# Linear attention in the second layer: where the inverse key norm enters the per-feature sum, and the semaphore waits around k_inv, kv and the sum matmuls

A Trainium2 kernel in raw Bass, reviewed for correctness before it was run.

## The reference

~~~python
import numpy as np
import jax
import jax.numpy as jnp
def _softmax(x, axis=-1):
    return jax.nn.softmax(x, axis=axis)
def _gelu(x):
    return jax.nn.gelu(x, approximate=True)
def _silu(x):
    return jax.nn.silu(x)
def _sigmoid(x):
    return jax.nn.sigmoid(x)
def _layernorm(x, axis=-1, eps=1e-05):
    m = jnp.mean(x, axis=axis, keepdims=True)
    v = jnp.var(x, axis=axis, keepdims=True)
    return (x - m) / jnp.sqrt(v + eps)
def _scatter_add(tgt, idx, src, axis=0):
    return tgt.at[idx].add(src)
def _segment_sum(src, seg, n):
    return jax.ops.segment_sum(src, seg, n)
kernel_name = 'mk_seq_preln_d2_jaxref_r8_526a00'
def setup_inputs(seed: int=0):
    np.random.seed(seed)
    _w = jnp.asarray
    def _L0_attn_setup():
        import jax, jax.numpy as jnp
        import numpy as np
        B, S, HID = (1, 512, 256)
        NH, NKV, D = (16, 4, 128)
        QPG = NH // NKV
        GROUP = (QPG + 2) * D
        TOTAL = NKV * GROUP
        key = jax.random.key(seed)
        k0, k1, k2 = jax.random.split(key, 3)
        x = jax.random.normal(k0, (B, S, HID), dtype=jnp.float32)
        weight_qkv = jax.random.normal(k1, (TOTAL, HID), dtype=jnp.float32) * 0.02
        weight_proj = jax.random.normal(k2, (HID, NH * D), dtype=jnp.float32) * 0.02
        return {'x': x, 'weight_qkv': weight_qkv, 'weight_proj': weight_proj}
    _L0_attn_in = _L0_attn_setup()
    def _L0_ffn_setup():
        import jax, jax.numpy as jnp
        import numpy as np
        LN_EPS = 1e-05
        Q_EPS = 1e-05
        def ternary_quantize(w):
            scale = jnp.mean(jnp.abs(w))
            return jnp.clip(jnp.round(w / (scale + Q_EPS)), -1.0, 1.0)
        def layernorm(x, gamma, beta):
            mu = jnp.mean(x, axis=-1, keepdims=True)
            var = jnp.mean(jnp.square(x - mu), axis=-1, keepdims=True)
            return (x - mu) * jax.lax.rsqrt(var + LN_EPS) * gamma + beta
        key = jax.random.key(seed)
        k_x, k_w = jax.random.split(key)
        B, S, D_IN, D_OUT = (4, 256, 256, 256)
        x = jax.random.normal(k_x, (B, S, D_IN), dtype=jnp.float32)
        std = np.sqrt(2.0 / D_OUT).astype(np.float32)
        weight = jax.random.normal(k_w, (D_OUT, D_IN), dtype=jnp.float32) * std
        bias = jnp.zeros((D_OUT,), dtype=jnp.float32)
        ln_gamma = jnp.ones((D_IN,), dtype=jnp.float32)
        ln_beta = jnp.zeros((D_IN,), dtype=jnp.float32)
        return {'x': x, 'weight': weight, 'bias': bias, 'ln_gamma': ln_gamma, 'ln_beta': ln_beta}
    _L0_ffn_in = _L0_ffn_setup()
    def _L1_attn_setup():
        import jax, jax.numpy as jnp
        import numpy as np
        ROPE_THETA = 10000.0
        def rope(t, rot_dim):
            S = t.shape[-2]
            half = rot_dim // 2
            inv_freq = 1.0 / ROPE_THETA ** (jnp.arange(0, rot_dim, 2, dtype=jnp.float32) / rot_dim)
            freqs = jnp.arange(S, dtype=jnp.float32)[:, None] * inv_freq[None, :]
            freqs = jnp.repeat(freqs, 2, axis=-1)
            cos, sin = (jnp.cos(freqs), jnp.sin(freqs))
            t_rot, t_pass = (t[..., :rot_dim], t[..., rot_dim:])
            x = t_rot.reshape(*t_rot.shape[:-1], half, 2)
            rh = jnp.stack([-x[..., 1], x[..., 0]], axis=-1).reshape(t_rot.shape)
            t_rot = t_rot * cos + rh * sin
            return jnp.concatenate([t_rot, t_pass], axis=-1)
        def feature_map(x):
            norm = jnp.sqrt(jnp.sum(x * x, axis=-1, keepdims=True))
            return x / jnp.maximum(norm, 1e-12)
        key = jax.random.key(seed)
        kx, kwi, kwo = jax.random.split(key, 3)
        B, S, D = (8, 512, 256)
        scale = 0.02
        return {'X': jax.random.normal(kx, (B, S, D), dtype=jnp.float32), 'W_in': jax.random.normal(kwi, (3 * D, D), dtype=jnp.float32) * scale, 'b_in': jnp.zeros((3 * D,), dtype=jnp.float32), 'W_out': jax.random.normal(kwo, (D, D), dtype=jnp.float32) * scale, 'b_out': jnp.zeros((D,), dtype=jnp.float32)}
    _L1_attn_in = _L1_attn_setup()
    def _L1_ffn_setup():
        import jax, jax.numpy as jnp
        import numpy as np
        DIM = 256
        HID = 704
        ZERO_POINT = 128.0
        def _qlinear(x, wq, scale):
            W = (wq.astype(jnp.float32) - ZERO_POINT) * scale[:, None]
            return jnp.einsum('bsd,hd->bsh', x, W)
        key = jax.random.key(seed)
        ks = jax.random.split(key, 7)
        B, S = (4, 256)
        sg = jax.random.uniform(ks[1], (HID,)) * (0.02 / np.sqrt(DIM)) + 0.0001
        su = jax.random.uniform(ks[3], (HID,)) * (0.02 / np.sqrt(DIM)) + 0.0001
        sd = jax.random.uniform(ks[5], (DIM,)) * (0.02 / np.sqrt(HID)) + 0.0001
        return {'x': jax.random.normal(ks[0], (B, S, DIM), dtype=jnp.float32), 'wq_gate': jax.random.randint(ks[2], (HID, DIM), 0, 32, dtype=jnp.int32), 's_gate': sg, 'wq_up': jax.random.randint(ks[4], (HID, DIM), 0, 32, dtype=jnp.int32), 's_up': su, 'wq_down': jax.random.randint(ks[6], (DIM, HID), 0, 32, dtype=jnp.int32), 's_down': sd}
    _L1_ffn_in = _L1_ffn_setup()
    _d = {'L0_attn_x': _L0_attn_in['x'], 'L0_attn_weight_qkv': _L0_attn_in['weight_qkv'], 'L0_attn_weight_proj': _L0_attn_in['weight_proj'], 'L0_ffn_weight': _L0_ffn_in['weight'], 'L0_ffn_bias': _L0_ffn_in['bias'], 'L0_ffn_ln_gamma': _L0_ffn_in['ln_gamma'], 'L0_ffn_ln_beta': _L0_ffn_in['ln_beta'], 'L1_attn_W_in': _L1_attn_in['W_in'], 'L1_attn_b_in': _L1_attn_in['b_in'], 'L1_attn_W_out': _L1_attn_in['W_out'], 'L1_attn_b_out': _L1_attn_in['b_out'], 'L1_ffn_wq_gate': _L1_ffn_in['wq_gate'], 'L1_ffn_s_gate': _L1_ffn_in['s_gate'], 'L1_ffn_wq_up': _L1_ffn_in['wq_up'], 'L1_ffn_s_up': _L1_ffn_in['s_up'], 'L1_ffn_wq_down': _L1_ffn_in['wq_down'], 'L1_ffn_s_down': _L1_ffn_in['s_down']}
    _x0 = _d['L0_attn_x']
    _d['L0_attn_x'] = jax.random.normal(jax.random.fold_in(jax.random.key(seed), 1), (8, 256, 256), dtype=_x0.dtype)
    del _x0
    return _d
def reference(L0_attn_x, L0_attn_weight_qkv, L0_attn_weight_proj, L0_ffn_weight, L0_ffn_bias, L0_ffn_ln_gamma, L0_ffn_ln_beta, L1_attn_W_in, L1_attn_b_in, L1_attn_W_out, L1_attn_b_out, L1_ffn_wq_gate, L1_ffn_s_gate, L1_ffn_wq_up, L1_ffn_s_up, L1_ffn_wq_down, L1_ffn_s_down):
    def _L0_attn_ref(x, weight_qkv, weight_proj):
        import jax, jax.numpy as jnp
        import numpy as np
        B, S, HID = (1, 512, 256)
        NH, NKV, D = (16, 4, 128)
        QPG = NH // NKV
        GROUP = (QPG + 2) * D
        TOTAL = NKV * GROUP
        b, s, _ = x.shape
        qkv = jnp.einsum('bsh,ph->bsp', x, weight_qkv).reshape(b, s, NKV, GROUP)
        q = qkv[..., :QPG * D].reshape(b, s, NKV, QPG, D)
        k = qkv[..., QPG * D:(QPG + 1) * D]
        v = qkv[..., (QPG + 1) * D:]
        scale = 1.0 / jnp.sqrt(jnp.float32(D))
        scores = jnp.einsum('bsgqd,btgd->bgqst', q, k) * scale
        causal = jnp.tril(jnp.ones((s, s), dtype=bool))
        scores = jnp.where(causal, scores, jnp.finfo(scores.dtype).min)
        attn = jax.nn.softmax(scores, axis=-1)
        out = jnp.einsum('bgqst,btgd->bsgqd', attn, v)
        out = out.reshape(b, s, NH * D)
        return jnp.einsum('bse,he->bsh', out, weight_proj)
    def _L0_ffn_ref(x, weight, bias, ln_gamma, ln_beta):
        import jax, jax.numpy as jnp
        import numpy as np
        LN_EPS = 1e-05
        Q_EPS = 1e-05
        def ternary_quantize(w):
            scale = jnp.mean(jnp.abs(w))
            return jnp.clip(jnp.round(w / (scale + Q_EPS)), -1.0, 1.0)
        def layernorm(x, gamma, beta):
            mu = jnp.mean(x, axis=-1, keepdims=True)
            var = jnp.mean(jnp.square(x - mu), axis=-1, keepdims=True)
            return (x - mu) * jax.lax.rsqrt(var + LN_EPS) * gamma + beta
        xn = layernorm(x, ln_gamma, ln_beta)
        w_q = ternary_quantize(weight)
        return jnp.einsum('bsi,oi->bso', xn, w_q) + bias
    def _L1_attn_ref(X, W_in, b_in, W_out, b_out):
        import jax, jax.numpy as jnp
        import numpy as np
        ROPE_THETA = 10000.0
        def rope(t, rot_dim):
            S = t.shape[-2]
            half = rot_dim // 2
            inv_freq = 1.0 / ROPE_THETA ** (jnp.arange(0, rot_dim, 2, dtype=jnp.float32) / rot_dim)
            freqs = jnp.arange(S, dtype=jnp.float32)[:, None] * inv_freq[None, :]
            freqs = jnp.repeat(freqs, 2, axis=-1)
            cos, sin = (jnp.cos(freqs), jnp.sin(freqs))
            t_rot, t_pass = (t[..., :rot_dim], t[..., rot_dim:])
            x = t_rot.reshape(*t_rot.shape[:-1], half, 2)
            rh = jnp.stack([-x[..., 1], x[..., 0]], axis=-1).reshape(t_rot.shape)
            t_rot = t_rot * cos + rh * sin
            return jnp.concatenate([t_rot, t_pass], axis=-1)
        def feature_map(x):
            norm = jnp.sqrt(jnp.sum(x * x, axis=-1, keepdims=True))
            return x / jnp.maximum(norm, 1e-12)
        D = X.shape[-1]
        QKV = jnp.einsum('bsd,ed->bse', X, W_in) + b_in
        Q, K, V = jnp.split(QKV, 3, axis=-1)
        rot_dim = D // 2
        Q = rope(Q, rot_dim)
        K = rope(K, rot_dim)
        A = jnp.sum(feature_map(K) * V, axis=-2)
        Y = A[:, None, :] * Q
        Y = jnp.einsum('bsd,ed->bse', Y, W_out) + b_out
        return Y + X
    def _L1_ffn_ref(x, wq_gate, s_gate, wq_up, s_up, wq_down, s_down):
        import jax, jax.numpy as jnp
        import numpy as np
        DIM = 256
        HID = 704
        ZERO_POINT = 128.0
        def _qlinear(x, wq, scale):
            W = (wq.astype(jnp.float32) - ZERO_POINT) * scale[:, None]
            return jnp.einsum('bsd,hd->bsh', x, W)
        gate = _qlinear(x, wq_gate, s_gate)
        gate = jax.nn.silu(gate)
        up = _qlinear(x, wq_up, s_up)
        return _qlinear(gate * up, wq_down, s_down)
    x = L0_attn_x
    x = x + _L0_attn_ref(_layernorm(x, axis=-1), L0_attn_weight_qkv, L0_attn_weight_proj)
    x = x + _L0_ffn_ref(_layernorm(x, axis=-1), L0_ffn_weight, L0_ffn_bias, L0_ffn_ln_gamma, L0_ffn_ln_beta)
    x = x + _L1_attn_ref(_layernorm(x, axis=-1), L1_attn_W_in, L1_attn_b_in, L1_attn_W_out, L1_attn_b_out)
    x = x + _L1_ffn_ref(_layernorm(x, axis=-1), L1_ffn_wq_gate, L1_ffn_s_gate, L1_ffn_wq_up, L1_ffn_s_up, L1_ffn_wq_down, L1_ffn_s_down)
    return x
_drawn_inputs = setup_inputs
def setup_inputs(seed=0):
    import zlib
    import numpy as np
    out = dict(_drawn_inputs(seed))
    spreads = {'L0_ffn_bias': (0.0, 0.8),
     'L0_ffn_ln_gamma': (1.0, 0.2),
     'L0_ffn_ln_beta': (0.0, 0.1),
     'L1_attn_b_in': (0.0, 0.8),
     'L1_attn_b_out': (0.0, 2.0)}
    factors = {'L1_attn_W_in': 8.0,
     'L1_attn_W_out': 8.0,
     'L1_ffn_s_gate': 8.0,
     'L1_ffn_s_up': 8.0,
     'L1_ffn_s_down': 8.0}
    for name, (base, spread) in spreads.items():
        noise = np.random.default_rng([zlib.crc32(name.encode()), seed]).standard_normal(out[name].shape)
        drawn = base * np.exp(spread * noise) if base else spread * noise
        out[name] = jnp.asarray(drawn.astype(out[name].dtype))
    for name, factor in factors.items():
        out[name] = (out[name] * factor).astype(out[name].dtype)
    return out
~~~

## The kernel before

This version passed the check below.

Parts that the change does not touch are left out, as marked.

~~~python
from contextlib import ExitStack
import numpy as np
import concourse.bass as bass
from concourse import mybir
F32 = mybir.dt.float32
F32R = mybir.dt.float32r
I32 = mybir.dt.int32
ALU = mybir.AluOpType
ACT = mybir.ActivationFunctionType
AX = mybir.AxisListType
P = 128
NB = 8
S = 256
D = 256
KT = D // P
ST = S // P
NH = 16
NG = 4
DH = 128
J = NH // 2
HEADS_PER_GROUP = NH // NG
H = 64
SCALE = float(1.0 / np.sqrt(np.float32(DH)))
EPS = 1e-5
MASKED = -3.0e38
HID = 704
ZERO_POINT = 128.0
HT = -(-HID // P)
HLAST = HID - (HT - 1) * P
CH = 1024
NRAW = 7
PASSES = ((0, 0), (0, 1), (1, 0))
def build(nc, x_in, wk_in, wv_in, wq_in, wp_in, wt_in, gb_in, bias_in, bin_in, win_in, wout_in, wgu_in, sgu_in,
          wd_in, rope_in, out):
    with ExitStack() as ctx:
        def sb(name, shape, dt=F32):
            return ctx.enter_context(nc.sbuf_tensor(name, shape, dt))
        def sem(name):
            return ctx.enter_context(nc.semaphore(name))
# ... lines 40 to 88 left out
        k_norm = sb("k_norm", [P, ST])
        k_inv = sb("k_inv", [P, ST])
        raw_t, abs_w = qkv[:, 1, 1, 0:2 * D], qkv[:, 1, 0, 0:2 * D]
        ternary_pos, ternary_neg = qkv[:, 0, 0, 0:2 * D], qkv[:, 0, 1, 0:2 * D]
# ... lines 93 to 95 left out
        q_sb = [qkv[:, q, :, 0:D] for q in range(2)]
        k_sb = [qkv[:, q, :, D:2 * D] for q in range(2)]
        k_cos = [qkv[:, q, 0, 2 * D:3 * D].rearrange("p (t e i) -> p t e i", t=ST, e=2) for q in range(2)]
        k_sin = [qkv[:, q, 1, 2 * D:3 * D].rearrange("p (t e i) -> p t e i", t=ST, e=2) for q in range(2)]
# ... lines 100 to 103 left out
        picked = [qkv[:, 1, 1, 2 * D + e * P:2 * D + (e + 1) * P] for e in range(2)]
        kv = flat_prob[:, 1024:1536].rearrange("p (t d) -> p t d", t=ST)
        gate = flat_prob[:, 0:512]
        k_square = gate.rearrange("p (t d) -> p t d", t=ST)
# ... lines 108 to 125 left out
        s_shifted = sb("s_gu_shifted", [P, 2, HT])
        ones = sb("ones", [P, P])
        abs_sum = sb("abs_sum", [P, 1])
        lo_sums = sb("lo_sums", [P, 4])
# ... lines 130 to 140 left out
        bank = [ctx.enter_context(nc.psum_tensor(f"bank{i}", [P, 512], F32)) for i in range(8)]
        bM, bQ, bS0, bS1, bT0, bT1, bO, bY = bank
        bS = (bS0, bS1)
        s_x = [sem(f"x_landed{b}") for b in range(NB)]
# ... lines 145 to 232 left out
        s_lkb = sem("k_norm_bounded")
        s_lki = sem("k_inv_ready")
        s_lkv = sem("kv_ready")
        s_lqe = sem("linear_q_copied")
        s_lqc = sem("q_rope_products")
# ... lines 238 to 244 left out
        s_guhi = sem("gate_up_weights_hi")
        s_lA = sem("A_in_psum")
        s_lAc = sem("A_copied")
        s_lyhi = sem("linear_yT_hi")
# ... lines 249 to 273 left out
        EARLY = ["k", ("q", 0)]
        LATE = ["v", ("q", 1), ("p", 0), ("q", 2), ("p", 1), ("q", 3), ("p", 2), ("p", 3)]
        CHUNKS = EARLY + LATE
# ... lines 277 to 293 left out
        LAYER_WEIGHTS = [
# ... lines 295 to 301 left out
        LANDED = {IN0: (0, 16), IN1: (0, 16), OUT: (1, 48), GU0: (2, 64), GU1: (2, 64), DOWN0: (3, 48), DOWN1: (3, 48)}
        INTS = (GU0, GU1, DOWN0, DOWN1)
# ... lines 304 to 317 left out
        def ternary_bank(n):
            return bO if isinstance(n, int) and n == NB - 1 else bM
        def z_of(n):
            return z_parts[isinstance(n, int) and n == NB - 1]
# ... lines 322 to 364 left out
        def _(pool):
            pool.memset(ident[:], 0.0).then_inc(s_const, 1)
            pool.memset(mask[:], 0.0).then_inc(s_const, 1)
            pool.memset(exponent[:, :], -0.5)
            pool.memset(ones[:, :], 1.0)
            pool.memset(minus_one[:, :], -1.0)
            pool.sem_inc(s_lrs, 1)
            pool.memset(lo_sums[:, :], 0.0)
            pool.wait_ge(s_const, 2)
            pool.affine_select(out=ident[:], in_=ident[:], compare_op=ALU.not_equal, fill=1.0, base=0,
                               pattern=[[-1, P]], channel_multiplier=1).then_inc(s_const, 1)
            pool.affine_select(out=mask[:, P:2 * P], in_=mask[:, P:2 * P], compare_op=ALU.is_ge, fill=MASKED,
                               base=0, pattern=[[-1, P]], channel_multiplier=1).then_inc(s_const, 1)
            def inv_std(call):
                wait_apart(pool, s_mo, call + 1)
                pool.tensor_scalar(variance[:, :], moments[:, :, 1], EPS, None, ALU.add).then_inc(s_var, 1)
                pool.wait_ge(s_var, call + 1)
                pool.tensor_tensor(rstd[:, :], variance[:, :], exponent[:, 0:ST], ALU.pow).then_inc(s_rs, 1)
            def inv_std_twice(n):
                wait_apart(pool, s_fvar, n + 1)
                pool.tensor_tensor(t_rstd[:, :], t_variance[:, :], exponent[:, 0:ST], ALU.pow).then_inc(s_frs, 1)
            def add_row(n, row):
                xs = x[:, bass.ds(ST * n, ST), :]
                return pool.tensor_tensor(xs, xs, biases[:, row:row + 1, :].to_broadcast([P, ST, D]), ALU.add)
            def ternary_bias(n):
                wait_apart(pool, s_fn, n + 1)
                add_row(n, 0).then_inc(s_fb, 1)
            def k_rotate(n):
                q = n % 2
                k = k_sb[q][:, :, 0:P].rearrange("p t (e i) -> p t e i", e=2)
                sin = rope[:, 1, :, 0, :].rearrange("p t (i e) -> p t e i", e=2)
                pool.wait_ge(s_lke, ST * n + ST)
                for e in range(2):
                    m = pool.tensor_tensor(k_sin[q][:, :, e, :], k[:, :, 1 - e, :], sin[:, :, e, :], ALU.mult)
                m.then_inc(s_lks, 1)
                pool.wait_ge(s_lks, n + 1)
                pool.wait_ge(s_lkc, n + 1)
                pool.tensor_tensor(k, k_cos[q], k_sin[q], ALU.add).then_inc(s_lr, 1)
            def q_rotate(n):
                pool.wait_ge(s_lqc, n + 1)
                if n > 1:
                    pool.wait_ge(s_lylo, n - 1)
                pool.tensor_tensor(q_sb[n % 2][:, 0, :].rearrange("p (t s) -> p t s", t=ST), q_cos, q_sin, ALU.add).then_inc(s_lqr, 1)
            def linear_scale(n):
                wait_apart(pool, s_lmo, n + 1)
                pool.tensor_scalar(l_variance[:, :], l_moments[:, :, 1], EPS, None, ALU.add).then_inc(s_lva, 1)
                pool.tensor_tensor(l_new[:, 0], l_moments[:, :, 0], minus_one[:, :], ALU.mult).then_inc(s_lva, 1)
                wait_apart(pool, s_lva, 2 * n + 2)
                pool.tensor_tensor(l_new[:, 1], l_variance[:, :], exponent[:, 0:ST], ALU.pow).then_inc(s_lrd, 1)
                wait_apart(pool, s_lrd, n + 1)
                at = bass.ds(ST * n, ST)
                pool.tensor_tensor(l_neg_mean[:, at], l_new[:, 0], ones[:, 0:ST], ALU.mult)
                pool.tensor_tensor(l_rstd[:, at], l_new[:, 1], ones[:, 0:ST], ALU.mult)
                pool.tensor_tensor(l_scale[:, 0, at], l_new[:, 1], ones[:, 0:ST], ALU.add)
                pool.tensor_tensor(l_scale[:, 1, at], l_new[:, 0], l_new[:, 1], ALU.mult).then_inc(s_lrs, 1)
            def k_inverse(n):
                pool.wait_ge(s_lsq, n + 1)
                pool.tensor_scalar(k_bound[:, :], k_norm[:, :], 1e-24, None, ALU.max).then_inc(s_lkb, 1)
                pool.wait_ge(s_lkb, n + 1)
                if n > 0:
                    pool.wait_ge(s_lkv, n)
                pool.tensor_tensor(k_inv[:, :], k_bound[:, :], exponent[:, 0:ST], ALU.pow).then_inc(s_lki, 1)
            def linear_bias(n):
                wait_apart(pool, s_lres1, n + 1)
                add_row(n, 1).then_inc(s_lres, 1)
            def normalise(n, j):
                wait_apart(pool, s_ri, J * n + j + 1)
                for r, (a, b) in enumerate(((0, P), (P, 3 * P))):
                    m = pool.tensor_scalar(prob[:, j % 2, 0, a:b], prob[:, j % 2, 0, a:b], rowinv[:, j % 2, r:r + 1], None, ALU.mult)
                m.then_inc(s_pn0, 1)
            def late_lo(i):
                n = CHUNKS.index(LATE[i])
                hi, lo = chunk_parts(LATE[i])[1]
                pool.wait_ge(s_raw[n], 16)
                pool.wait_ge(s_wph, i + 1)
                pool.tensor_tensor(lo, raw[:, n % NRAW, :], f32(hi), ALU.subtract).then_inc(s_wpool, 1)
            def gated_weights_lo(n, part):
                src, (high, low), _ = LAYER_WEIGHTS[n]
                at = slice(part * HID // 2, (part + 1) * HID // 2)
                pool.wait_ge(s_qp, J * NB - 2)
                pool.wait_ge(s_lwhi, n + 1)
                pool.tensor_tensor(low[:, at], src[:, at], f32(high[:, at]), ALU.subtract).then_inc(s_gwlo, 1)
            def in_weights_lo(n):
                src, (high, low), _ = LAYER_WEIGHTS[n]
                pool.wait_ge(s_lwhi, n + 1)
                for some, hi, lo in zip(by_pairs(src), by_halves(high), by_halves(low)):
                    m = pool.tensor_tensor(lo, some, f32(hi), ALU.subtract)
                m.then_inc(s_inlo, 1)
            def batch(n, last):
                for j in range(J):
                    if isinstance(n, int) and n == 0 and j + 4 < len(LATE):
                        late_lo(j + 4)
                    if j < J - 2 or not last:
                        normalise(*ahead(n, j, 2))
                    if not (isinstance(n, int) and n == 0):
                        if j == 0:
                            inv_std_twice(n - 1)
                        if j == 1:
                            ternary_bias(n - 1)
                    if j == 2 and not last:
                        inv_std(n + 1)
                    if last:
                        if j in (2, 3):
                            in_weights_lo(IN0 if j == 2 else IN1)
                        if j == 4:
                            gated_weights_lo(GU0, 0)
                            gated_weights_lo(GU0, 1)
                        if j == 6:
                            gated_weights_lo(GU0, 2)
                            gated_weights_lo(GU0, 3)
                            gated_weights_lo(GU1, 0)
                    if j == J - 1 and not last and not (isinstance(n, int) and n == 0):
                        linear_scale(n - 1)
            pool.wait_ge(s_var, 1)
            pool.tensor_tensor(rstd[:, :], variance[:, :], exponent[:, 0:ST], ALU.pow).then_inc(s_rs, 1)
            late_lo(0)
            late_lo(1)
            late_lo(2)
            normalise(0, 0)
            late_lo(3)
            normalise(0, 1)
# ... lines 486 to 544 left out
        def _(pe):
# ... lines 546 to 631 left out
            def attend(n, j):
# ... lines 633 to 636 left out
                pe.wait_ge(s_pTlo, 2 * t + 1)
                mm3(pe, bO[:, :], lambda a: v[:, a, 0, g * DH:(g + 1) * DH], lambda a: pT0[:, a, :], True, False)
                pe.wait_ge(s_vlo, 2 * n + 2)
                pe.wait_ge(s_pTlo, 2 * t + 2)
                late = bO[:, :].rearrange("p (h s) -> p h s", h=2)[:, :, P:2 * P]
                m = mm3(pe, late, lambda a: v[:, a, 1, g * DH:(g + 1) * DH],
                        lambda a: pT1[:, a, :].rearrange("p (h s) -> p h s", h=2), False, True)
# ... lines 644 to 659 left out
            def batch(n, last):
                for j in range(J):
# ... lines 662 to 669 left out
                    if isinstance(n, int) and n == 0:
                        if j == 2:
                            pe.wait_ge(s_vlo, 2)
                            pe.wait_ge(s_abs, 1)
                            pe.matmul(bM[:, 0:1], ones[:, :], abs_sum[:, 0:1], start=True, stop=True).then_inc(s_absp, 1)
                    elif j == 3:
                        ternary(n - 1, bM)
# ... lines 677 to 702 left out
                out_project(n, J - 1)
            def ternary_transpose(n):
                pe.wait_ge(s_fn, n + 1)
                transposes(ternary_bank(n), txn).then_inc(s_fT, 1)
            def ternary(n, out):
                pe.wait_ge(s_flo, n + 1)
                if isinstance(n, int) and n == 0:
                    pe.wait_ge(s_tern, 1)
                for t in range(ST):
                    for k in range(KT):
                        for a in range(2):
                            m = pe.matmul(out[:, t * D:(t + 1) * D], zT[:, a, k, t * P:(t + 1) * P], tern[:, k, :],
                                          start=k + a == 0, stop=k + a == 2, skip_group_check=True)
                m.then_inc(s_fp, 1)
            def linear_constants():
                pe.wait_ge(s_half, 1)
                pe.wait_ge(s_bq, 1)
                for f in range(2):
                    for t in range(ST):
                        at = (f * ST + t) * P
                        m = pe.transpose(bM[:, at:at + P], by_token[:, f, t], ident[:])
                m.then_inc(s_ctp, 1)
            def linear_transpose(n):
                pe.wait_ge(s_ln, n + 1)
                if n == 0:
                    pe.wait_ge(s_fa, NB - 1)
                else:
                    pe.wait_ge(s_llo, n)
                transposes(bM, xn).then_inc(s_lT, 1)
            bKV = ((bS0, bS1), (bT0, bT1))
            def linear_kv(n, t):
                out = bKV[n % 2][t]
                pe.wait_ge(s_llo, n + 1)
                if n == 0:
                    pe.wait_ge(s_blo, 1)
                    pe.wait_ge(s_inlo, 2)
                    pe.wait_ge(s_mx, 2 * J * NB)
                elif n == 1:
                    pe.wait_ge(s_pTlo, 2 * J * NB)
                else:
                    pe.wait_ge(s_lkv, n - 1)
                for k in range(KT):
                    mm3(pe, out[:, :], lambda a: xTs[n % 2][:, a, k, t * P:(t + 1) * P], lambda a: lin_w[:, a, k, D:3 * D],
                        k == 0, False)
                pe.matmul(out[:, :], mean_rows, kv_bias, start=False, stop=True, skip_group_check=True).then_inc(s_kvp, 1)
            def linear_q(n):
                if n == 0:
                    pe.wait_ge(s_llo, 1)
                    pe.wait_ge(s_inlo, 2)
                    pe.wait_ge(s_qlo, J * NB)
                else:
                    pe.wait_ge(s_lqe, n)
                    pe.wait_ge(s_lqc, n)
                for e in range(2):
                    for k in range(KT):
                        m = mm3(pe, bQ[:, e * S:(e + 1) * S], lambda a: lin_w[:, a, k, e * P:(e + 1) * P],
                                lambda a: xTs[n % 2][:, a, k, :], k == 0, k == KT - 1)
                m.then_inc(s_qTp, 1)
            def linear_sum(n):
                pe.wait_ge(s_lkv, n + 1)
                if n == 0:
                    pe.wait_ge(s_olo, J * NB)
                else:
                    pe.wait_ge(s_lAc, n)
                if n == 2:
                    pe.wait_ge(s_fz, NB)
                if n == 3:
                    pe.wait_ge(s_fa, NB)
                if n == NB - 1:
                    pe.wait_ge(s_flag, 1)
                for e in range(2):
                    for t in range(ST):
                        m = pe.matmul(bO[:, e:e + 1], kv[:, t, e * P:(e + 1) * P], ones[:, 0:1], start=t == 0, stop=t == ST - 1)
                m.then_inc(s_lA, 1)
            def linear_out(n):
                pe.wait_ge(s_lylo, n + 1)
                if n == 0:
                    pe.wait_ge(s_outlo, 1)
                    pe.wait_ge(s_ya, NB)
                else:
                    pe.wait_ge(s_la, n)
                for t in range(ST):
                    for k in range(KT):
                        m = mm3(pe, bY[:, t * D:(t + 1) * D], lambda a: yT[:, a, k, t * P:(t + 1) * P],
                                lambda a: lin_out[:, a, k, :], k == 0, k == KT - 1)
                m.then_inc(s_lo, 1)
            def linear(n):
                if n > 1:
                    linear_kv(n, 0)
                linear_transpose(n + 1) if n + 1 < NB else gated_transpose(0)
                linear_sum(n - 1)
                linear_kv(n, 1)
                if n == 2:
                    pe.wait_ge(s_lAc, n)
                    ternary_transpose(NB - 1)
                if n == 3:
                    pe.wait_ge(s_lAc, n)
                    ternary(NB - 1, bO)
                if n == NB - 1:
                    pe.wait_ge(s_los, 4)
                    pe.wait_ge(s_lAc, n)
                    pe.matmul(bO[:, 8:12], ones[:, :], lo_sums[:, :], start=True, stop=True).then_inc(s_lop, 1)
                linear_q(n)
                if n == NB - 1:
                    gated_transpose(1)
                linear_out(n - 1)
            bG, bU, bD = (bS0, bT0), (bS1, bT1), (bQ, bO)
            def gated_transpose(b):
                pe.wait_ge(s_gn, b + 1)
                if isinstance(b, int) and b == 0:
                    pe.wait_ge(s_llo, NB)
                else:
                    pe.wait_ge(s_glo, b)
                transposes(bM, xn).then_inc(s_gT, 1)
            def gate_and_up(m, i, weight_parts):
                u = HT * m + i
                if i == 0:
                    pe.wait_ge(s_glo, 2 * m + 2)
                if isinstance(m, int) and m == 0 and i == 0:
                    pe.wait_ge(s_gwlo, 8)
                if isinstance(m, int) and m == 0 and i < 2:
                    pe.wait_ge(s_lkv, NB - 1 + i)
                if i == HT - 1:
                    wait_apart(pe, s_gh, u - 1)
                    for k in range(KT):
                        mm = mm3(pe, bG[i % 2][:, :], lambda a: gate_up_last[a][:, k].rearrange("p g n -> p (g n)"),
                                 lambda a: xT4[:, m, a, k, :], k == 0, k == KT - 1, PASSES[:1 + weight_parts])
                    mm.then_inc(s_gg, 1)
                    return
                for g, (bank_of, done) in enumerate(((bG, s_gg), (bU, s_gu_))):
                    if not (isinstance(m, int) and m == 0 and i < 2):
                        wait_apart(pe, s_gh, u - 1)
                    for k in range(KT):
# ... lines 836 to 876 left out
            def keep_busy(count):
                for _ in range(count):
                    pe.transpose(bO[:, 0:P], ident[:], ident[:])
            pe.wait_ge(s_const, 4)
            keep_busy(20)
# ... lines 882 to 923 left out
        def _(act):
# ... lines 925 to 948 left out
            def o_hi(n, j):
                hi(oT[:, j % 2, 0], bO[:, :], (s_op, J * n + j + 1), s_ohi)
            def exps(n, j):
                t = J * n + j
# ... lines 953 to 1088 left out
            def kv_bias_hi():
                act.wait_ge(s_sp, 2 * J * NB)
                act.activation(mean_rows, ones[:, :], ACT.Copy, scale=1.0 / H)
                for some, hi in zip(by_pairs(b_in[:, D:3 * D]), by_halves(kv_bias)):
                    m = act.activation(hi, some, ACT.Copy)
# ... lines 1094 to 1103 left out
            def constants():
                act.wait_ge(s_ctp, 1)
                act.activation(rope[:, :, :, 1, :], bM[:, :].rearrange("p (f t s) -> p f t s", f=2, t=ST), ACT.Copy).then_inc(s_ctc, 1)
            bKV = ((bS0, bS1), (bT0, bT1))
            def linear_k(n, t):
                out = bKV[n % 2][t]
                act.wait_ge(s_kvp, ST * n + t + 1)
                act.activation(k_sb[n % 2][:, t, :], out[:, 0:D], ACT.Copy).then_inc(s_lke, 1)
                if n > 0 and t == 0:
                    act.wait_ge(s_lkb, n)
# ... lines 1114 to 1123 left out
            def linear_y(n):
                act.wait_ge(s_lA, n + 1)
                if n > 0:
                    act.wait_ge(s_lylo, n)
                act.activation(A_sb[:, :], bO[:, 0:2], ACT.Copy).then_inc(s_lAc, 1)
                act.wait_ge(s_lAc, n + 1)
                act.wait_ge(s_lqr, n + 1)
# ... lines 1131 to 1226 left out
        def _(dve):
# ... lines 1228 to 1237 left out
            def ln_apply(call, b):
                dve.wait_ge(s_mo, call + 1)
                dve.wait_ge(s_rs, call + 1)
                for t in range(ST):
                    m = dve.tensor_scalar(xn[:, t, :], x_tile(b, t), moments[:, t, 0:1], rstd[:, t:t + 1],
                                          ALU.subtract, ALU.mult)
                return m
            def lo(out, src, hi, waits, done):
# ... lines 1246 to 1271 left out
            def o_lo(n, j):
                lo(oT[:, j % 2, 1], bO[:, :], oT[:, j % 2, 0], (s_ohi, J * n + j + 1), s_olo)
            def row_max(n, j):
                t = J * n + j
# ... lines 1276 to 1295 left out
            def normalise(n, j):
                dve.wait_ge(s_ri, J * n + j + 1)
                for r, (a, b) in enumerate(((0, P), (P, 3 * P))):
                    m = dve.tensor_scalar(prob[:, j % 2, 1, a:b], prob[:, j % 2, 1, a:b],
                                          rowinv[:, j % 2, 2 + r:3 + r], None, ALU.mult)
                m.then_inc(s_pn1, 1)
            def add_y(n):
# ... lines 1303 to 1381 left out
            def ternary_weights(part):
                if part == 0:
                    dve.wait_ge(s_absp, 1)
                    dve.tensor_scalar(scale_eps[:, :], bM[:, 0:1], 1.0 / (D * D), EPS, ALU.mult, ALU.add).then_inc(s_half, 1)
                    dve.wait_ge(s_half, 1)
                    dve.tensor_scalar(half_scale[:, 0:1], scale_eps[:, :], 0.5, None, ALU.mult)
                    dve.tensor_scalar(half_scale[:, 1:2], scale_eps[:, :], -0.5, None, ALU.mult).then_inc(s_half, 1)
                if part == 1:
                    dve.wait_ge(s_half, 2)
# ... lines 1391 to 1395 left out
                if part == 3:
                    dve.wait_ge(s_tpos, 2)
                    dve.tensor_scalar(tern.rearrange("p k n -> p (k n)"), ternary_neg[:, :], -1.0, None, ALU.mult).then_inc(s_tern, 1)
            def out_weights_lo():
                src, (high, low), _ = LAYER_WEIGHTS[OUT]
# ... lines 1401 to 1416 left out
            def pick_q_bias():
                dve.wait_ge(s_bq, 1)
                for e in range(2):
                    m = dve.tensor_tensor_reduce(picked[e], b_q[:, e * P:(e + 1) * P], ident[:], 1.0, 0.0, ALU.mult, ALU.add,
                                                 q_bias[:, e:e + 1])
                m.then_inc(s_qbias, 1)
            def ternary_moments(n):
                wait_apart(dve, s_ya, n + 1)
                for t in range(ST):
                    m = dve.bn_stats(t_stats[:, t, :], x_tile(n, t))
                m.then_inc(s_fst, 1)
                wait_apart(dve, s_fst, n + 1)
                for t in range(ST):
                    m = dve.bn_aggr(t_moments[:, t, :], t_stats[:, t, :])
                m.then_inc(s_fmo, 1)
                dve.wait_ge(s_fmo, n + 1)
                dve.tensor_scalar(t_variance[:, :], t_moments[:, :, 1], 1.0 + EPS, EPS * EPS, ALU.mult, ALU.add).then_inc(s_fvar, 1)
            def ternary_apply(n):
                dve.wait_ge(s_frs, n + 1)
                for t in range(ST):
                    m = dve.tensor_scalar(txn[:, t, :], x_tile(n, t), t_moments[:, t, 0:1], t_rstd[:, t:t + 1],
                                          ALU.subtract, ALU.mult)
                m.then_inc(s_fn, 1)
            def ternary_lo(n):
                lo(zT[:, 1].rearrange("p k s -> p (k s)"), z_of(n), zT[:, 0].rearrange("p k s -> p (k s)"), (s_fhi, n + 1), s_flo)
            def add_bank(n, out_bank, out_ready, residual_ready, done):
                dve.wait_ge(out_ready, n + 1)
                dve.wait_ge(residual_ready, n + 1)
                xs = x[:, bass.ds(ST * n, ST), :].rearrange("p t d -> p (t d)")
                dve.tensor_tensor(xs, out_bank[:, :], xs, ALU.add).then_inc(done, 1)
            def linear_apply(n):
                dve.wait_ge(s_lrs, n + 2)
                dve.wait_ge(*((s_xTp, NB) if n == 0 else (s_lT, n)))
                for t in range(ST):
                    u = ST * n + t
                    m = dve.tensor_scalar(xn[:, t, :], x_tile(n, t), l_neg_mean[:, u:u + 1], l_rstd[:, u:u + 1],
                                          ALU.add, ALU.mult)
                m.then_inc(s_ln, 1)
            def linear_x_lo(n, q):
                lo(xTs[q][:, 1].rearrange("p k s -> p (k s)"), bM[:, :], xTs[q][:, 0].rearrange("p k s -> p (k s)"), (s_lhi, n + 1), s_llo)
            bKV = ((bS0, bS1), (bT0, bT1))
            def k_cosine(n):
                q = n % 2
                dve.wait_ge(s_lke, ST * n + ST)
                k = k_sb[q][:, :, 0:P].rearrange("p t (e i) -> p t e i", e=2)
                cos = rope[:, 0, :, 0, :].rearrange("p t (i e) -> p t e i", e=2)
                dve.tensor_tensor(k_cos[q], k, cos, ALU.mult).then_inc(s_lkc, 1)
            def q_products(n):
                dve.wait_ge(s_lqe, n + 1)
                if n == 0:
                    dve.wait_ge(s_ctc, 1)
                else:
                    dve.wait_ge(s_lqr, n)
                q = bQ[:, 0:S].rearrange("p (t s) -> p t s", t=ST)
                dve.scalar_tensor_tensor(q_cos, q, q_bias[:, 0:1], cos_T, ALU.add, ALU.mult)
                for e in range(2):
                    into, of = slice(e * H, (e + 1) * H), slice((1 - e) * H, (2 - e) * H)
                    m = dve.scalar_tensor_tensor(q_sin[into], q[of], q_bias[of, 0:1], sin_T[of], ALU.add, ALU.mult)
                m.then_inc(s_lqc, 1)
            def linear_kv(n):
                dve.wait_ge(s_lr, n + 1)
                dve.wait_ge(s_lki, n + 1)
                if n > 0:
                    dve.wait_ge(s_lA, n)
                for t in range(ST):
                    m = dve.scalar_tensor_tensor(kv[:, t, :], k_sb[n % 2][:, t, :], k_inv[:, t:t + 1],
                                                 bKV[n % 2][t][:, D:2 * D], ALU.mult, ALU.mult)
                m.then_inc(s_lkv, 1)
            def linear_y_lo(n):
                for e in range(2):
                    dve.wait_ge(s_lyhi, 2 * n + e + 1)
                    m = dve.scalar_tensor_tensor(yT[:, 1, e, :], q_sb[n % 2][:, e, :], A_sb[:, e:e + 1],
                                                 f32(yT[:, 0, e, :]), ALU.mult, ALU.subtract)
                m.then_inc(s_lylo, 1)
            def linear(n):
                linear_x_lo(n + 1, (n + 1) % 2) if n + 1 < NB else gated_x_lo(0)
                linear_y_lo(n - 1)
                if n == NB - 1:
                    gated_apply(1)
                k_cosine(n)
                if n == NB - 2:
                    gated_apply(0)
                if n < NB - 2:
                    linear_apply(n + 2)
                if n == NB - 1:
                    dve.wait_ge(s_lop, 1)
                    dve.tensor_reduce(lo_sum[:, :], bO[:, 8:12], AX.X, ALU.add).then_inc(s_lor, 1)
                    dve.wait_ge(s_lor, 1)
                    dve.tensor_scalar(lo_flag[:, :], lo_sum[:, :], 0.0, None, ALU.is_gt).then_inc(s_flag, 1)
                    linear_kv(n)
                    gated_x_lo(1)
                q_products(n)
                if n < NB - 1:
                    linear_kv(n)
                if n == 1:
                    ternary_apply(NB - 1)
                if n == 2:
                    ternary_lo(NB - 1)
                if n == 3:
                    add_bank(NB - 1, bO, s_fp, s_fb, s_fa)
                add_bank(n - 1, bY, s_lo, s_lres, s_la)
                if n in (2, 3):
                    linear_moments(NB + n - 4)
                if n == 4:
                    down_weights_lo(0, 3 * D, DOWN0)
                if n == 5:
                    down_weights_lo(3 * D, HT * D, DOWN1)
                if n in (NB - 3, NB - 2):
                    ln_moments(n + 3, n + 3 - NB)
            def down_weights_lo(first, last, landed):
                dve.wait_ge(s_lwhi, landed + 1)
                dve.scalar_tensor_tensor(down_room[1][:, first:last], raw_d[:, first:last].bitcast(I32), -ZERO_POINT,
                                         f32(down_room[0][:, first:last]), ALU.add, ALU.subtract).then_inc(s_dwlo, 1)
            def gated_apply(b):
                if isinstance(b, int) and b == 0:
                    dve.wait_ge(s_lT, NB)
                else:
                    dve.wait_ge(s_gT, b)
                ln_apply(NB + b, b).then_inc(s_gn, 1)
            def gated_x_lo(b, m=0, q=None):
                q = b if q is None else q
                dve.wait_ge(s_ghi, b + 1)
                dve.tensor_tensor(xT4[:, m, 1, :, q * S:(q + 1) * S], bM[:, :].rearrange("p (k s) -> p k s", k=KT),
                                  f32(xT4[:, m, 0, :, q * S:(q + 1) * S]), ALU.subtract).then_inc(s_glo, 1)
            def hidden_tile(m, i):
                u = HT * m + i
                if i < HT - 1:
# ... lines 1544 to 1549 left out
                else:
                    up, scale, rows = bG[i % 2], s_shifted[:, 1, i:i + 1], slice(HLAST, 2 * HLAST)
                dve.scalar_tensor_tensor(hidden[i % 2][rows, :], up[rows, :], scale[rows], gate[rows, :], ALU.mult,
                                         ALU.mult).then_inc(s_gh, 1)
            def hidden_lo(m, i):
                dve.wait_ge(s_ghh, HT * m + i + 1)
# ... lines 1556 to 1561 left out
            def scale_down(b, q):
                dve.wait_ge(s_gd, b + 1)
                dve.wait_ge(s_ga, b + 1)
                for t in range(ST):
                    m = dve.tensor_tensor(scaled[q][:, t, :], bD[q][:, t * D:(t + 1) * D], biases[:, 2, :], ALU.mult)
                m.then_inc(s_gsc, 1)
            def last_tile():
# ... lines 1569 to 1571 left out
                for b in range(2):
                    of = slice(b * S, (b + 1) * S)
                    dve.wait_ge(s_zs, b + 1)
                    dve.scalar_tensor_tensor(hidden[(HT - 1) % 2][low, of], bG[(HT - 1) % 2][low, of],
                                             s_shifted[low, 1, HT - 1:HT], gate[low, of], ALU.mult, ALU.mult).then_inc(s_zh, 1)
                for b in range(2):
                    of = slice(b * S, (b + 1) * S)
# ... lines 1579 to 1581 left out
            def gated(m, first, last):
                for i in range(HT):
# ... lines 1584 to 1600 left out
                    if not last:
# ... lines 1602 to 1607 left out
                        if i in (0, 2) and not (first and i == 0):
                            ln_moments(NB + 2 * m + 2 + i // 2, 2 * m + 2 + i // 2)
            bG, bU, bD = (bS0, bT0), (bS1, bT1), (bQ, bO)
            dve.wait_ge(s_const, 4)
            for t in range(ST):
# ... lines 1613 to 1619 left out
            dve.wait_ge(s_mo, 1)
            dve.tensor_scalar(variance[:, :], moments[:, :, 1], 1.0, EPS, ALU.mult, ALU.add).then_inc(s_var, 1)
            dve.wait_ge(s_rs, 1)
            for t in range(ST):
                dve.tensor_scalar(xn[:, t, :], x_tile(0, t), moments[:, t, 0:1], rstd[:, t:t + 1], ALU.subtract,
                                  ALU.mult).then_inc(s_xn0, 1)
            dve.sem_inc(s_xn, 1)
            early(0, 0)
# ... lines 1628 to 1672 left out
            for t in range(ST):
                dve.tensor_tensor(scaled[1][:, t, :], bD[1][:, t * D:(t + 1) * D], biases[:, 2, :], ALU.mult).then_inc(s_gsc, 1)
                dve.wait_ge(s_gsc, b + t + 1)
                dve.tensor_tensor(x_tile(b, t), x_tile(b, t), scaled[1][:, t, :], ALU.add).then_inc(s_gl, 1)
def kernel(**inputs):
# ... lines 1678 to 1713 left out
    for name, a in arrays.items():
# ... lines 1715 to 1719 left out
        aps.append(nc.dram_tensor("in_" + name, a.shape, mybir.dt.from_np(a.dtype), kind="ExternalInput").ap())
    out = nc.dram_tensor("out", (NB, S, D), F32, kind="ExternalOutput").ap()
# ... lines 1722 to 1724 left out
~~~

## The change

The linear attention needs A = Σ_t k·v / ‖k‖ per feature. The vector engine now forms the unscaled product k·v, and the inverse norm `k_inv` becomes the moving column of the matmul that sums over tokens, in place of a column of ones. The vector engine therefore no longer waits for the norm chain, which can run beside the rotation and the product. The waits move with the reader: PE waits for `s_lki` before the sum, and Pool waits for `s_lA` before it overwrites `k_inv`.

~~~diff
--- before.py
+++ after.py
@@ -421,9 +421,9 @@
                 pool.wait_ge(s_lsq, n + 1)
                 pool.tensor_scalar(k_bound[:, :], k_norm[:, :], 1e-24, None, ALU.max).then_inc(s_lkb, 1)
                 pool.wait_ge(s_lkb, n + 1)
                 if n > 0:
-                    pool.wait_ge(s_lkv, n)
+                    pool.wait_ge(s_lA, n)
                 pool.tensor_tensor(k_inv[:, :], k_bound[:, :], exponent[:, 0:ST], ALU.pow).then_inc(s_lki, 1)
             def linear_bias(n):
                 wait_apart(pool, s_lres1, n + 1)
                 add_row(n, 1).then_inc(s_lres, 1)
@@ -759,8 +759,9 @@
                                 lambda a: xTs[n % 2][:, a, k, :], k == 0, k == KT - 1)
                 m.then_inc(s_qTp, 1)
             def linear_sum(n):
                 pe.wait_ge(s_lkv, n + 1)
+                pe.wait_ge(s_lki, n + 1)
                 if n == 0:
                     pe.wait_ge(s_olo, J * NB)
                 else:
                     pe.wait_ge(s_lAc, n)
@@ -771,9 +772,9 @@
                 if n == NB - 1:
                     pe.wait_ge(s_flag, 1)
                 for e in range(2):
                     for t in range(ST):
-                        m = pe.matmul(bO[:, e:e + 1], kv[:, t, e * P:(e + 1) * P], ones[:, 0:1], start=t == 0, stop=t == ST - 1)
+                        m = pe.matmul(bO[:, e:e + 1], kv[:, t, e * P:(e + 1) * P], k_inv[:, t:t + 1], start=t == 0, stop=t == ST - 1)
                 m.then_inc(s_lA, 1)
             def linear_out(n):
                 pe.wait_ge(s_lylo, n + 1)
                 if n == 0:
@@ -1474,14 +1475,12 @@
                     m = dve.scalar_tensor_tensor(q_sin[into], q[of], q_bias[of, 0:1], sin_T[of], ALU.add, ALU.mult)
                 m.then_inc(s_lqc, 1)
             def linear_kv(n):
                 dve.wait_ge(s_lr, n + 1)
-                dve.wait_ge(s_lki, n + 1)
                 if n > 0:
                     dve.wait_ge(s_lA, n)
                 for t in range(ST):
-                    m = dve.scalar_tensor_tensor(kv[:, t, :], k_sb[n % 2][:, t, :], k_inv[:, t:t + 1],
-                                                 bKV[n % 2][t][:, D:2 * D], ALU.mult, ALU.mult)
+                    m = dve.tensor_tensor(kv[:, t, :], k_sb[n % 2][:, t, :], bKV[n % 2][t][:, D:2 * D], ALU.mult)
                 m.then_inc(s_lkv, 1)
             def linear_y_lo(n):
                 for e in range(2):
                     dve.wait_ge(s_lyhi, 2 * n + e + 1)
~~~

## The check

The check is the build for the chip, then a run in the instruction-level simulator with its race detector on. The run must end, and the outputs must be finite and agree with the reference within bounds. The ways it can end:

A. it passes
B. a data race: two accesses to the same memory (SBUF, PSUM or DRAM) that nothing orders, a PSUM bank conflict among them
C. a semaphore race: a wait that different increments can meet, or an increment or clear that is not ordered with a wait and can change what the wait sees
D. deadlock or hang: instructions wait on each other for ever, whether the build finds the cycle, the simulator stops, or the run times out
E. NaN or inf turns up in an output or on the way
F. wrong values: finite, but they differ from the reference by more than the check allows
G. a read of memory that was never written or still holds another tile's data, or an access out of bounds
H. the build refuses the kernel: no space, an operand or instruction that the hardware rules do not allow, or a check of the builder such as low-precision accumulation
I. the chip stops the program with an error

## The review, before the run

**k_inv, write to read.** Pool writes it in `k_inverse(n)` and increments `s_lki` on that instruction. The only reader shown is now `linear_sum(n)`, which gained `pe.wait_ge(s_lki, n + 1)`. Each trip adds one increment, so the count is exact.

**k_inv, read to overwrite.** There is one buffer. `k_inverse(n)` waits `s_lA >= n`. `linear_sum(n-1)` raises `s_lA` to n on the last of its four matmuls, and PE completes matmuls in order. The old wait on `s_lkv` would not by itself have covered PE's reads, and it was replaced.

**Deadlock.** `s_lsq >= n+1` needs the keys of `linear_kv(n, 1)`. PE issues that after `linear_sum(n-1)`, so Pool's new wait adds no dependency. For PE, the old `s_lkv >= n+1` already implied `s_lki >= n+1`. The last trip, `linear_sum(7)`, needs `s_lki = 8`, and `k_inverse(7)` needs `s_lA = 7`. No cycle appears.

**k_bound, k_norm.** ACT still waits `s_lkb >= n` before new norms. Pool's rewrite of `k_bound` still follows the previous `pow`, now through `linear_sum`'s wait on `s_lki`.

**kv.** The DVE still waits `s_lA >= n` before overwriting it, and PE still waits `s_lkv`. Safe.

**k_sb.** ACT overwrites parity n%2 after `s_kvp` of n+2, and PE's matmuls there wait `s_lkv >= n+1`. Unchanged.

**Dropped transitive order.** `s_lkv` used to imply `s_lki`, hence `s_lsq`, hence that ACT had finished squaring the keys. The square itself is in omitted lines. It must read PSUM: Pool rotates `k_sb` in place after only `s_lke`, `s_lks` and `s_lkc`, which would race with a square reading `k_sb`.

- PE overwriting the K/V banks: `linear_kv(n+2, ·)` follows `linear_sum(n)` in PE order, and that now waits `s_lki >= n+1`. Safe.
- `gate_and_up(0, 1)` on bT0/bT1: it follows `s_glo >= 2`. That needs ACT's high part of the transpose which PE issues after `linear_q(7)`, so later than the keys of trip 7. Safe if ACT follows PE's order.
- DVE reading V in the bank whose K half ACT squares: `s_lr` proves the copies finished, not the square of t=1. For n < 7, `q_products(n)` comes first and waits `s_lqe >= n+1`. That covers the square if ACT handles q after k, as PE does in `linear(n)`. For n = 7, `linear_kv(n)` precedes `q_products(n)`, and no visible wait covers the square on bT1.

The last case is the place that deserves the least trust. Both accesses are reads, of disjoint columns, so no data can change. The Trainium skill's PSUM page, however, counts concurrent reads by two engines in one bank and quadrant as a collision. `q_products` waiting on `s_lqe` rather than `s_qTp` suggests that the author serialises such reads.

In time there is slack. A 256-element PSUM read on ACT takes about (172+256)/1.2 ≈ 360 ns after the copy. The DVE must wait for two Pool products of 128 elements and an add of 256, roughly 1.1 µs at the 2.6 cycles per element of the skill's GPSIMD page. The accesses should not overlap. Only a detector that demands an ordering edge between two reads would object, and omitted ACT or Pool order may supply one.

**Semaphore races.** `s_lA` and `s_lki` each have one visible producer and only rise. Safe.

**Shapes and dtypes.** `k_inv[:, t:t+1]` is [128, 1] fp32, like `ones[:, 0:1]`. The contraction is over tokens, and `k_inv` column t matches `kv[:, t]`. The start and stop flags are untouched. `tensor_tensor` takes one SBUF and one PSUM input, which is legal.

**Numerics.** The factor is only moved. Unscaled products are of order ten, and `k_bound` still clamps at 1e-24. `k_inv` is fully written before it is read, so no NaN arises.

Chances: A 0.69, B 0.23, C 0.01, D 0.02, E 0.01, F 0.02, G 0.01, H 0.01, I 0.00.

Forecast: A

## The result

The version failed with a data race.

~~~text
PsumBankConflict: PSUM bank conflict (core 0): DVE READ(bank5) and the earlier Activation READ(bank5) both use PSUM bank 5, partitions 0-31, and nothing orders them: the earlier instruction is Activation instruction #703 and engine DVE is only synchronized with Activation instructions through #702. Two engines may not access one 2048-byte PSUM bank within the same 32-partition quadrant at the same time, reads included and whether or not their bytes overlap (here partitions 0-127 on Activation and 0-127 on DVE): the bank is one single-ported RAM per partition and the hardware does not arbitrate. On trn2 the NEFF runs to completion and NRT reports TRAINIUM_NC_ERROR_TYPE_PSUM_COLLISION (NRT_EXEC_COMPLETED_WITH_ERR, code 1004), a colliding read can return corrupted data and a colliding Activation or DVE write is mostly dropped; measured for every pairing of a PE write, an Activation read or write and a DVE read or write in one block, clean across quadrants and across banks. Order the two with a semaphore wait, or put them on different banks. (neuron-cc's scheduler fences such pairs, in a pass concourse does not run; Tile serializes the accesses to each PSUM bank.)
Prior Instruction I-4550 : ACT Activation out=[dt.float32@prob_set+256:[[1536, 128], [1, 256]], dt.float32@k_norm_set+1:[[2, 128], [1, 1]]] in=[dt.float32@bank5_set:[[512, 128], [1, 256]], 0, 1, 0] func=ActivationFunctionType.Square  update:S[k_norm_squared]++1
Current Instruction I-5767 : DVE TensorTensor out=[dt.float32@prob_set+1280:[[1536, 128], [1, 256]]] in=[dt.float32@qkv_set+2560:[[3072, 128], [1, 256]], dt.float32@bank5_set+256:[[512, 128], [1, 256]]] op=AluOpType.mult  update:S[kv_ready]++1
~~~

## The repair

A later version passed the same check. Against the failing version:

~~~diff
--- before.py
+++ after.py
@@ -1470,18 +1470,19 @@
                     dve.wait_ge(s_lqr, n)
                 q = bQ[:, 0:S].rearrange("p (t s) -> p t s", t=ST)
                 dve.scalar_tensor_tensor(q_cos, q, q_bias[:, 0:1], cos_T, ALU.add, ALU.mult)
                 for e in range(2):
                     into, of = slice(e * H, (e + 1) * H), slice((1 - e) * H, (2 - e) * H)
                     m = dve.scalar_tensor_tensor(q_sin[into], q[of], q_bias[of, 0:1], sin_T[of], ALU.add, ALU.mult)
                 m.then_inc(s_lqc, 1)
             def linear_kv(n):
                 dve.wait_ge(s_lr, n + 1)
+                dve.wait_ge(s_lsq, n + 1)
                 if n > 0:
                     dve.wait_ge(s_lA, n)
                 for t in range(ST):
                     m = dve.tensor_tensor(kv[:, t, :], k_sb[n % 2][:, t, :], bKV[n % 2][t][:, D:2 * D], ALU.mult)
                 m.then_inc(s_lkv, 1)
             def linear_y_lo(n):
                 for e in range(2):
                     dve.wait_ge(s_lyhi, 2 * n + e + 1)
                     m = dve.scalar_tensor_tensor(yT[:, 1, e, :], q_sb[n % 2][:, e, :], A_sb[:, e:e + 1],
@@ -1498,21 +1499,21 @@
                 if n < NB - 2:
                     linear_apply(n + 2)
                 if n == NB - 1:
                     dve.wait_ge(s_lop, 1)
                     dve.tensor_reduce(lo_sum[:, :], bO[:, 8:12], AX.X, ALU.add).then_inc(s_lor, 1)
                     dve.wait_ge(s_lor, 1)
                     dve.tensor_scalar(lo_flag[:, :], lo_sum[:, :], 0.0, None, ALU.is_gt).then_inc(s_flag, 1)
                     linear_kv(n)
                     gated_x_lo(1)
-                q_products(n)
                 if n < NB - 1:
                     linear_kv(n)
+                q_products(n)
                 if n == 1:
                     ternary_apply(NB - 1)
                 if n == 2:
                     ternary_lo(NB - 1)
                 if n == 3:
                     add_bank(NB - 1, bO, s_fp, s_fb, s_fa)
                 add_bank(n - 1, bY, s_lo, s_lres, s_la)
                 if n in (2, 3):
                     linear_moments(NB + n - 4)
~~~

## Which parts matter

Each of these was run through the same check:

- only the part of the repair at lines 1479 to 1479 (from `if n > 0:`) of the failing version: passed the check
- only the part of the repair at lines 1507 to 1510 (from `q_products(n)`) of the failing version: failed with a data race, as before

## Why

**Where the two instructions are.** `bank5` is the sixth name in `bM, bQ, bS0, bS1, bT0, bT1, bO, bY = bank`, so it is bT1. In `bKV = ((bS0, bS1), (bT0, bT1))` it serves t=1 of odd trips.

The DVE operand `qkv_set+2560` agrees. With 3072 elements per row, it is q=1 (1536) plus t=1 (768) plus the K columns from D (256). The output `prob_set+1280` is `kv[:, 1, :]`, since 1024 + 256 = 1280. The instruction is therefore the second `dve.tensor_tensor(kv[:, t, :], ...)` of an odd `linear_kv(n)`, reading V from columns 256 to 511 of bT1.

The ACT instruction is the `Square` that reads K from columns 0 to 255 of the same bank. It accumulates into `k_norm` column 1 and increments `k_norm_squared`, which must be `s_lsq`, whose declaration is left out.

**The lost edge.** Before the change, DVE waited `dve.wait_ge(s_lki, n + 1)`. Pool raises `s_lki` in `k_inverse(n)`, which begins with `pool.wait_ge(s_lsq, n + 1)`. So a wait that looked as if it guarded only `k_inv` also held DVE back until ACT had squared the keys.

The new product does not read `k_inv`, and the wait was deleted. The new `pe.wait_ge(s_lki, n + 1)` in `linear_sum` orders PE, not DVE.

**What was left.** `dve.wait_ge(s_lr, n + 1)` leads back to `k_rotate(n)`. That waits on `s_lke`, raised by ACT's copies into `k_sb`, and on `s_lkc`, raised by DVE itself. `dve.wait_ge(s_lA, n)` concerns the previous trip. The chain thus reaches ACT's copy of t=1 but not the square. This fits the message, where DVE is synchronized through #702 and the square is #703.

The columns are disjoint and both accesses are reads. The rule is per bank and 32-partition quadrant, so it is broken all the same.

**The repair.** The part that adds `dve.wait_ge(s_lsq, n + 1)` passed on its own. The printed square of t=1 carries the increment, and `k_inverse(n)` counts one increment per trip. ACT runs in order, so the wait covers t=0 as well.

It is a cure. It restores a real semaphore order between the two reads. It also keeps what the change was after, because DVE still does not wait for Pool's clamp and `pow`.

Moving `q_products(n)` after `linear_kv(n)` failed on its own with a data race, so it has no part in the cure. It leaves the statement order of trip NB - 1 as it was. For trips 1 to 6 it takes away the `dve.wait_ge(s_lqe, n + 1)` that used to stand before the product. It looks like a scheduling change that the direct wait makes permissible.

**Not settled.** The operands fix the parity, not the trip. Trip 7 fits best: there `linear_kv(n)` is issued before `q_products(n)`, while in trips 1 to 6 the wait on `s_lqe` comes first. Whether `s_lqe` covers the square there depends on ACT code that is left out. The message of the second partial run is not printed, so its bank is unknown.

## On a chip

It can do harm if the two reads overlap in time: the Trainium skill's PSUM page reports that a ScalarE read and a VectorE read of one bank and quadrant raise `PSUM_COLLISION`, even in disjoint columns, and that colliding reads mostly return wrong data. Whether they would overlap in this kernel is not shown. ACT's square seems to follow closely on its copy while DVE must first wait for Pool's rotation, so the collision may be rare, but no semaphore rules it out.

## The review in hindsight

The review found the cause and then chose another letter. Under "Dropped transitive order" it traced `s_lkv` through `s_lki` to `s_lsq`, inferred a square that reads PSUM, and named `linear_kv(7)` on bT1 as uncovered. It gave B 0.23 and forecast A.

The step that went wrong is "In time there is slack", ending in "The accesses should not overlap." An estimate of durations stood in for an ordering edge. The check was stated to run with a race detector, and "Only a detector that demands an ordering edge between two reads would object" describes such a detector.

"Both accesses are reads, of disjoint columns, so no data can change" also misses what the PSUM page cited in the next sentence says: colliding reads mostly return wrong data.

The hope that omitted ACT or Pool order might supply an edge could not be checked from the printed lines. But the diff shows the one visible edge being deleted and none put in its place on DVE, which should have outweighed that hope.

## What to carry to other kernels

When a wait is deleted because its operand is no longer read, follow that semaphore back through its producer's own waits and list every other order it carried. Each of those orders that two accesses still depend on needs a direct wait or another proven path. Check PSUM by bank and quadrant: two engines that only read disjoint columns still need an edge. An estimate that one engine will finish first is not an edge.
